# GNN edge-pipeline rework: activation function for SMU, tie-sum PSUM layout, Pool wait placement and Vector self-waits

A Trainium2 kernel in raw Bass, reviewed for correctness before it was run.

## The reference

~~~python
import numpy as np
import jax
import jax.numpy as jnp
def _softmax(x, axis=-1):
    return jax.nn.softmax(x, axis=axis)
def _gelu(x):
    return jax.nn.gelu(x, approximate=True)
def _silu(x):
    return jax.nn.silu(x)
def _sigmoid(x):
    return jax.nn.sigmoid(x)
def _layernorm(x, axis=-1, eps=1e-05):
    m = jnp.mean(x, axis=axis, keepdims=True)
    v = jnp.var(x, axis=axis, keepdims=True)
    return (x - m) / jnp.sqrt(v + eps)
def _scatter_add(tgt, idx, src, axis=0):
    return tgt.at[idx].add(src)
def _segment_sum(src, seg, n):
    return jax.ops.segment_sum(src, seg, n)
kernel_name = 'mk_gnn_preln_d1_gnn_r8_4bba0d'
def setup_inputs(seed: int=0):
    np.random.seed(seed)
    _w = jnp.asarray
    def _rec_inputs():
        import jax
        import jax.numpy as jnp
        _gk = jax.random.key(seed)
        x = -0.000202 + 1 * jax.random.normal(jax.random.fold_in(_gk, 1), (12500, 128), jnp.float32)
        src = jax.random.randint(jax.random.fold_in(_gk, 2), (400000,), 0, 12500, jnp.int32)
        dst = jnp.minimum((12500 * jax.random.uniform(jax.random.fold_in(_gk, 3), (400000,)) ** 2.0).astype(jnp.int32), 99999)
        _o = jnp.argsort(dst, stable=True)
        src = src[_o]
        dst = dst[_o]
        edge_attr_20 = jax.random.uniform(jax.random.fold_in(_gk, 12), (400000, 20), jnp.float32, 0.0, 1)
        edge_weight = jax.random.uniform(jax.random.fold_in(_gk, 13), (400000,), jnp.float32, 0.0, 0.999998)
        return (x, src, dst, edge_attr_20, edge_weight)
    x, src, dst, edge_attr_20, edge_weight = _rec_inputs()
    def _L0_gnn_setup():
        import jax, jax.numpy as jnp
        import numpy as np
        from jax.scipy.special import erf
        N_NODES = 6250
        N_EDGES = 100000
        N_BASIS = 128
        N_RBF = 20
        N_FILT = 128
        def smu(x, alpha=0.01, mu=2.5):
            return ((1 + alpha) * x + (1 - alpha) * x * erf(mu * (1 - alpha) * x)) / 2
        key = jax.random.key(seed)
        ks = jax.random.split(key, 16)
        x = jax.random.normal(ks[0], (N_NODES, N_BASIS), dtype=jnp.float32)
        f_ij = jax.random.uniform(ks[1], (N_EDGES, N_RBF), dtype=jnp.float32)
        rcut_ij = jax.random.uniform(ks[2], (N_EDGES,), dtype=jnp.float32)
        idx_i = jnp.sort(jax.random.randint(ks[3], (N_EDGES,), 0, N_NODES))
        idx_j = jax.random.randint(ks[4], (N_EDGES,), 0, N_NODES)
        s = lambda n: 1.0 / np.sqrt(n)
        W_in2f = jax.random.normal(ks[5], (N_FILT, N_BASIS), dtype=jnp.float32) * s(N_BASIS)
        W_f1 = jax.random.normal(ks[6], (N_FILT, N_RBF), dtype=jnp.float32) * s(N_RBF)
        b_f1 = jnp.zeros((N_FILT,), jnp.float32)
        W_f2 = jax.random.normal(ks[7], (N_FILT, N_FILT), dtype=jnp.float32) * s(N_FILT)
        b_f2 = jnp.zeros((N_FILT,), jnp.float32)
        W_o1 = jax.random.normal(ks[8], (N_BASIS, N_FILT), dtype=jnp.float32) * s(N_FILT)
        b_o1 = jnp.zeros((N_BASIS,), jnp.float32)
        W_o2 = jax.random.normal(ks[9], (N_BASIS, N_BASIS), dtype=jnp.float32) * s(N_BASIS)
        b_o2 = jnp.zeros((N_BASIS,), jnp.float32)
        return dict(x=x, f_ij=f_ij, rcut_ij=rcut_ij, idx_i=idx_i, idx_j=idx_j, W_in2f=W_in2f, W_f1=W_f1, b_f1=b_f1, W_f2=W_f2, b_f2=b_f2, W_o1=W_o1, b_o1=b_o1, W_o2=W_o2, b_o2=b_o2)
    _L0_gnn_all = _L0_gnn_setup()
    _L0_gnn_in = {k: v for k, v in _L0_gnn_all.items() if k in ('W_in2f', 'W_f1', 'b_f1', 'W_f2', 'b_f2', 'W_o1', 'b_o1', 'W_o2', 'b_o2')}
    del _L0_gnn_all
    return {'x': x, 'src': src, 'dst': dst, 'edge_attr_20': edge_attr_20, 'edge_weight': edge_weight, 'L0_gnn_W_in2f': _L0_gnn_in['W_in2f'], 'L0_gnn_W_f1': _L0_gnn_in['W_f1'], 'L0_gnn_b_f1': _L0_gnn_in['b_f1'], 'L0_gnn_W_f2': _L0_gnn_in['W_f2'], 'L0_gnn_b_f2': _L0_gnn_in['b_f2'], 'L0_gnn_W_o1': _L0_gnn_in['W_o1'], 'L0_gnn_b_o1': _L0_gnn_in['b_o1'], 'L0_gnn_W_o2': _L0_gnn_in['W_o2'], 'L0_gnn_b_o2': _L0_gnn_in['b_o2']}
def reference(x, src, dst, edge_attr_20, edge_weight, L0_gnn_W_in2f, L0_gnn_W_f1, L0_gnn_b_f1, L0_gnn_W_f2, L0_gnn_b_f2, L0_gnn_W_o1, L0_gnn_b_o1, L0_gnn_W_o2, L0_gnn_b_o2):
    import jax
    import jax.numpy as jnp
    def _L0_gnn_ref(x, f_ij, rcut_ij, idx_i, idx_j, W_in2f, W_f1, b_f1, W_f2, b_f2, W_o1, b_o1, W_o2, b_o2):
        import jax, jax.numpy as jnp
        import numpy as np
        from jax.scipy.special import erf
        N_NODES = 6250
        N_EDGES = 100000
        N_BASIS = 128
        N_RBF = 20
        N_FILT = 128
        def smu(x, alpha=0.01, mu=2.5):
            return ((1 + alpha) * x + (1 - alpha) * x * erf(mu * (1 - alpha) * x)) / 2
        h = x @ W_in2f.T
        Wij = smu(f_ij @ W_f1.T + b_f1) @ W_f2.T + b_f2
        Wij = Wij * rcut_ij[:, None]
        x_ij = h[idx_j] * Wij
        agg = jax.ops.segment_sum(x_ij, idx_i, num_segments=h.shape[0])
        out = smu(agg @ W_o1.T + b_o1) @ W_o2.T + b_o2
        return out
    h = jnp.maximum(_layernorm(x, axis=-1), 0.0)
    x = x + _L0_gnn_ref(h, edge_attr_20, edge_weight, src, dst, L0_gnn_W_in2f, L0_gnn_W_f1, L0_gnn_b_f1, L0_gnn_W_f2, L0_gnn_b_f2, L0_gnn_W_o1, L0_gnn_b_o1, L0_gnn_W_o2, L0_gnn_b_o2)
    return x
_drawn_inputs = setup_inputs
def setup_inputs(seed=0):
    import zlib
    import numpy as np
    out = dict(_drawn_inputs(seed))
    spreads = {'L0_gnn_b_f1': (0.0, 0.1),
     'L0_gnn_b_f2': (0.0, 0.1),
     'L0_gnn_b_o1': (0.0, 0.1),
     'L0_gnn_b_o2': (0.0, 0.1)}
    factors = {}
    for name, (base, spread) in spreads.items():
        noise = np.random.default_rng([zlib.crc32(name.encode()), seed]).standard_normal(out[name].shape)
        drawn = base * np.exp(spread * noise) if base else spread * noise
        out[name] = jnp.asarray(drawn.astype(out[name].dtype))
    for name, factor in factors.items():
        out[name] = (out[name] * factor).astype(out[name].dtype)
    return out
~~~

## The kernel before

This version failed with a data race:

~~~text
PsumBankConflict: PSUM bank conflict (core 0): PE WRITE(p_tie) and the earlier DVE READ(p_tie) both use PSUM bank 6, partitions 0-31, and nothing orders them: the earlier instruction is DVE instruction #262 and engine PE is only synchronized with DVE instructions through #260. Two engines may not access one 2048-byte PSUM bank within the same 32-partition quadrant at the same time, reads included and whether or not their bytes overlap (here partitions 0-127 on DVE and 0-127 on PE): the bank is one single-ported RAM per partition and the hardware does not arbitrate. On trn2 the NEFF runs to completion and NRT reports TRAINIUM_NC_ERROR_TYPE_PSUM_COLLISION (NRT_EXEC_COMPLETED_WITH_ERR, code 1004), a colliding read can return corrupted data and a colliding Activation or DVE write is mostly dropped; measured for every pairing of a PE write, an Activation read or write and a DVE read or write in one block, clean across quadrants and across banks. Order the two with a semaphore wait, or put them on different banks. (neuron-cc's scheduler fences such pairs, in a pass concourse does not run; Tile serializes the accesses to each PSUM bank.)
[cut]
~~~

~~~python
import numpy as np
import concourse.bass as bass
from concourse import mybir
from contextlib import ExitStack
F32, BF16, I32 = mybir.dt.float32, mybir.dt.bfloat16, mybir.dt.int32
ALU = mybir.AluOpType
ACT = mybir.ActivationFunctionType
LANES = 128
TILES_U = 4
UNIT = LANES * TILES_U
UNITS_P = 2
PAIR = UNIT * UNITS_P
TILES_P = TILES_U * UNITS_P
BODY = 4
TABLES = TILES_P
NODE_P = 125
NODE_G = 4
SMU_C = 1.01 / 0.99
SMU_W = 0.99 / 2
SMU_S = 2.5 * 0.99
EPS = 1e-5
class Count:
    def __init__(self, base, per_iter=0, i=None):
        self.base, self.per_iter, self.i = base, per_iter, i
    def value(self, times=1, plus=0):
        fixed = self.base * times + plus
        return fixed if self.i is None else self.i * (self.per_iter * times) + fixed
def wait_for(eng, sem, at, times=1, plus=0):
    v = at.value(times, plus)
    if at.i is None and v <= 0:
        return
    eng.wait_ge(sem, v)
def build(nc, n_nodes, n_edges, F, R, t):
    n_units = n_edges // UNIT
    n_pairs = n_units // UNITS_P
    n_tiles = n_edges // LANES
    n_iter = n_units // BODY
    node_tiles = n_nodes // NODE_P
    node_groups = node_tiles // NODE_G
    rows = n_nodes + LANES
    h_table = nc.dram_tensor("h_table", [n_nodes, F], F32, kind="Internal")
    tables = [nc.dram_tensor(f"sum_table{k}", [rows, F], F32, kind="Internal") for k in range(TABLES)]
    ctx = ExitStack()
    with ctx:
        def sb(name, shape, dt=F32):
            return ctx.enter_context(nc.sbuf_tensor(name, shape, dt))
        def ps(name, shape, dt=F32):
            return ctx.enter_context(nc.psum_tensor(name, shape, dt))
        def sem(name):
            return ctx.enter_context(nc.semaphore(name))
        ident = sb("ident", [LANES, LANES])
        ones_bf = sb("ones_bf", [LANES, LANES], BF16)
        zero_rows = sb("zero_rows", [LANES, 2 * F])
        tie_weight = sb("tie_weight", [LANES, 1])
        tie_limit = sb("tie_limit", [LANES, 1])
        lane = sb("lane", [LANES, 1])
        eps = sb("eps", [LANES, 1])
        w_in = sb("w_in", [F, F])
        w_f1 = sb("w_f1", [LANES, F])
        w_f2 = sb("w_f2", [F, F])
        w_o1 = sb("w_o1", [F, F])
        w_o2 = sb("w_o2", [F, F])
        b_o1 = sb("b_o1", [F, 1])
        b_o1s = sb("b_o1s", [F, 1])
        b_o2 = sb("b_o2", [LANES, F])
        b_f2 = sb("b_f2", [1, 3, F])
        b_f2_part = sb("b_f2_part", [1, 3, F], BF16)
        b_f2_rows = sb("b_f2_rows", [LANES, TILES_U, F], BF16)
        x_all = sb("x_all", [NODE_P, node_tiles, F])
        mean_var = sb("mean_var", [NODE_P, node_tiles, 2])
        stats = sb("stats", [NODE_P, node_tiles, 6])
        rstd = sb("rstd", [NODE_P, node_tiles])
        shift = sb("shift", [NODE_P, node_tiles])
        hn = sb("hn", [NODE_P, 2, NODE_G, F])
        hT = sb("hT", [F, 2, NODE_G, NODE_P])
        h_out = sb("h_out", [NODE_P, 2, NODE_G, F])
        src_i = sb("src_i", [LANES, n_tiles], I32)
        dst_i = sb("dst_i", [LANES, n_tiles + TILES_P], I32)
        META = 3
        meta = sb("meta", [LANES, META, n_tiles])
        meta_p = sb("meta_p", [LANES, 2, META, TILES_P])
        dst_p = sb("dst_p", [LANES, 2, TILES_P], I32)
        attr = sb("attr", [LANES, 2, PAIR])
        src_bc = sb("src_bc", [LANES, 2, PAIR], I32)
        hg = sb("hg", [LANES, 2, TILES_P, F])
        y_sb = sb("y_sb", [LANES, 2, TILES_P, F])
        row_idx = sb("row_idx", [LANES, 2, TILES_P], I32)
        erf = sb("erf", [F, 2, UNIT])
        act1 = sb("act1", [F, 2, UNIT])
        same = sb("same", [LANES, 2, TILES_U, LANES])
        msg = sb("msg", [LANES, 2, TILES_U, F])
        redirect = sb("redirect", [LANES, TILES_U])
        p_z = [ps(f"p_z{v}", [LANES, UNIT]) for v in range(2)]
        p_w = [ps(f"p_w{v}", [LANES, TILES_U, F]) for v in range(2)]
        p_y = [ps(f"p_y{v}", [LANES, TILES_U, F]) for v in range(2)]
        p_tie = ps("p_tie", [LANES, 2, TILES_U])
        s_ld = sem("s_ld")
        s_meta = sem("s_meta")
        s_zero = sem("s_zero")
        s_pool = sem("s_pool")
        s_dve = sem("s_dve")
        s_bf2 = sem("s_bf2")
        s_act = sem("s_act")
        s_hn, s_hT, s_hTs, s_hm, s_ho = (sem(n) for n in ("s_hn", "s_hT", "s_hTs", "s_hm", "s_ho"))
        s_hst = [sem(f"s_hst{b}") for b in range(2)]
        s_a_done = sem("s_a_done")
        s_attr = [sem(f"s_attr{q}") for q in range(2)]
        s_srcbc = [sem(f"s_srcbc{q}") for q in range(2)]
        s_hg = [sem(f"s_hg{q}") for q in range(2)]
        s_scat = [sem(f"s_scat{k}") for k in range(TABLES)]
        s_z, s_erf, s_smu, s_w, s_msg, s_same, s_y, s_ysb, s_idx, s_rot = (
            sem(n) for n in ("s_z", "s_erf", "s_smu", "s_w", "s_msg", "s_same", "s_y", "s_ysb", "s_idx", "s_rot"))
        s_dst = sem("s_dst")
        s_metap = sem("s_metap")
        s_red = sem("s_red")
        s_tab = [sem(f"s_tab{b}") for b in range(2)]
        s_ot = [sem(f"s_ot{b}") for b in range(2)]
        s_sum, s_aT, s_aTs, s_u, s_oe, s_os, s_om, s_of, s_ub, s_acc = (
            sem(n) for n in ("s_sum", "s_aT", "s_aTs", "s_u", "s_oe", "s_os", "s_om", "s_of", "s_ub", "s_acc"))
        N_LD = 10
        x_view = t["x"].rearrange("(p n) f -> p n f", p=NODE_P)
        h_view = h_table[:, :].rearrange("(p n) f -> p n f", p=NODE_P)
        out_view = t["out"].rearrange("(p n) f -> p n f", p=NODE_P)
        tab_view = [tb[0:n_nodes, :].rearrange("(p n) f -> p n f", p=NODE_P) for tb in tables]
        tab_in = [hg, y_sb]
        block = ctx.enter_context(nc.Block())
        @block.sync
        def _(sp):
            sp.dma_start(x_all[:, :, :], x_view).then_inc(s_ld, 16)
            for dst, src in ((w_in[:, :], t["w_inT"]), (w_f2[:, :], t["w_f2T"]),
                             (w_o1[:, :], t["w_o1T"]), (w_o2[:, :], t["w_o2T"]),
                             (b_o1[:, :], t["b_o1"]), (b_f2[0:1, 0, :], t["b_f2"]),
                             (b_o2[:, :], t["b_o2"].partition_broadcast(LANES))):
                sp.dma_start(dst, src).then_inc(s_ld, 16)
            sp.wait_ge(s_pool, 1)
            sp.dma_start(w_f1[0:R, :], t["w_f1T"]).then_inc(s_ld, 16)
            sp.dma_start(w_f1[R:R + 1, :], t["b_f1"]).then_inc(s_ld, 16)
            sp.dma_start(src_i[:, :], t["src_col"]).then_inc(s_meta, 16)
            sp.dma_start(dst_i[:, 0:n_tiles], t["dst_col"]).then_inc(s_meta, 16)
            sp.dma_start(meta[:, 2, :], t["weight_col"]).then_inc(s_meta, 16)
            sp.wait_ge(s_dve, 3)
            for part in range(3):
                for k in range(TILES_U):
                    sp.dma_start(b_f2_rows[part:part + 1, k, :], b_f2_part[0:1, part, :]).then_inc(s_bf2, 16)
            with sp.Fori(0, node_groups) as g:
                sp.wait_ge(s_ho, g + 1)
                sp.dma_start(h_view[:, bass.ds(g * NODE_G, NODE_G), :],
                             h_out[:, 0, :, :]).then_inc(s_hst[0], 16)
                sp.wait_ge(s_hst[0], (g + 1) * 16)
                sp.sem_inc(s_a_done, 1)
            def load_pair(p, q):
                wait_for(sp, s_z, p, 2, -2)
                sp.dma_start(attr[0:R, q, :], t["attrT"][:, bass.ds(p.value() * PAIR, PAIR)]).then_inc(s_attr[q], 16)
                wait_for(sp, s_same, p, 2, -2)
                sp.dma_start(src_bc[:, q, :],
                             t["src"][:, bass.ds(p.value() * PAIR, PAIR)].partition_broadcast(LANES)).then_inc(s_srcbc[q], 16)
            sp.wait_ge(s_pool, 2)
            for q in range(2):
                load_pair(Count(q), q)
            with sp.Fori(1, n_iter) as i:
                for q in range(2):
                    load_pair(Count(q, 2, i), q)
            with sp.Fori(0, node_groups) as g:
                sp.wait_ge(s_of, g + 1)
                sp.dma_start(out_view[:, bass.ds(g * NODE_G, NODE_G), :], h_out[:, 0, :, :]).then_inc(s_ot[0], 16)
                sp.wait_ge(s_ot[0], (g + 1) * 16)
                sp.sem_inc(s_acc, 1)
        @block.gpsimd
        def _(pool):
            pool.memset(w_f1[:, :], 0.0).then_inc(s_pool, 1)
            pool.memset(attr[:, :, :], 1.0).then_inc(s_pool, 1)
            pool.memset(zero_rows[:, :], 0.0)
            pool.memset(ones_bf[:, :], 1.0)
            pool.memset(eps[:, :], EPS)
            pool.memset(b_f2_rows[:, :, :], 0.0)
            pool.iota(lane[:, :], pattern=[[0, 1]], base=0, channel_multiplier=1,
                      allow_small_or_imprecise_dtypes=True)
            pool.memset(dst_i[:, n_tiles:], 0)
            pool.memset(ident[:, :], 0.0).then_inc(s_pool, 1)
            pool.wait_ge(s_pool, 3)
            pool.affine_select(out=ident[:, :], in_=ident[:, :], compare_op=ALU.not_equal, fill=1.0, base=0,
                               pattern=[[-1, LANES]], channel_multiplier=1).then_inc(s_pool, 1)
            pool.wait_ge(s_pool, 4)
            for k, tb in enumerate(tables):
                whole = rows // (2 * LANES)
                flat = tb[0:whole * 2 * LANES, :].rearrange("(n p two) f -> p n (two f)", p=LANES, two=2)
                pool.dma_start(flat, zero_rows[:, :].unsqueeze(1).to_broadcast([LANES, whole, 2 * F])).then_inc(s_zero, 16)
                left = rows - whole * 2 * LANES
                if left:
                    pool.dma_start(tb[whole * 2 * LANES:rows, :], zero_rows[0:left, 0:F]).then_inc(s_zero, 16)
            pool.wait_ge(s_zero, 16 * TABLES * (2 if rows % (2 * LANES) else 1))
            pool.wait_ge(s_a_done, node_groups)
            def gather(p, q):
                wait_for(pool, s_dst, p, 1, 1)
                for k in range(TILES_P):
                    pool.wait_ge(s_pool, 4)
                    pool.indirect_dma_start(out=hg[:, q, k, :], out_offset=None, in_=h_table[:, :],
                                            in_offset=bass.IndirectOffsetOnAxis(ap=dst_p[:, q, k:k + 1], axis=0),
                                            ).then_inc(s_hg[q], 16)
            def scatter(p, q):
                for v in range(UNITS_P):
                    wait_for(pool, s_idx, p, 2, v + 1)
                    wait_for(pool, s_ysb, p, 2, v + 1)
                    for k in range(v * TILES_U, (v + 1) * TILES_U):
                        wait_for(pool, s_scat[k], p, 16)
                        pool.wait_ge(s_pool, 4)
                        pool.indirect_dma_start(out=tables[k][:, :],
                                                out_offset=bass.IndirectOffsetOnAxis(ap=row_idx[:, q, k:k + 1], axis=0),
                                                in_=y_sb[:, q, k, :], in_offset=None,
                                                compute_op=ALU.add).then_inc(s_scat[k], 16)
                    pool.sem_inc(s_rot, 1)
            gather(Count(0), 0)
            gather(Count(1), 1)
            scatter(Count(0), 0)
            with pool.Fori(1, n_iter) as i:
                gather(Count(0, 2, i), 0)
                scatter(Count(-1, 2, i), 1)
                gather(Count(1, 2, i), 1)
                scatter(Count(0, 2, i), 0)
            scatter(Count(n_pairs - 1), 1)
            for k in range(TABLES):
                pool.wait_ge(s_scat[k], 16 * n_pairs)
            with pool.Fori(0, node_groups) as g:
                pool.wait_ge(s_sum, g)
                for k in range(TABLES):
                    pool.dma_start(tab_in[k // 4][0:NODE_P, (k // 2) % 2, (k % 2) * 4:(k % 2) * 4 + 4, :],
                                   tab_view[k][:, bass.ds(g * NODE_G, NODE_G), :]).then_inc(s_tab[0], 16)
        @block.scalar
        def _(act):
            act.wait_ge(s_dve, 4)
            act.wait_ge(s_pool, 4)
            act.activation(rstd[:, :], mean_var[:, :, 1], ACT.Sqrt, bias=eps[0:NODE_P, :]).then_inc(s_act, 1)
            act.wait_ge(s_dve, 6)
            with act.Fori(0, node_groups) as g:
                act.wait_ge(s_hT, g)
                for k in range(NODE_G):
                    last = act.activation(hn[:, 0, k, :], x_all[:, bass.ds(g * NODE_G + k, 1), :].rearrange("p a f -> p (a f)"),
                                          ACT.Relu, bias=shift[:, bass.ds(g * NODE_G + k, 1)],
                                          scale=rstd[:, bass.ds(g * NODE_G + k, 1)])
                last.then_inc(s_hn, 1)
                act.wait_ge(s_hm, g + 1)
                act.wait_ge(s_a_done, g)
                act.copy(h_out[:, 0, :, :], p_w[0][0:NODE_P, :, :]).then_inc(s_ho, 1)
            def erf_of(n, v):
                wait_for(act, s_z, n, 1, 1)
                wait_for(act, s_smu, n, 1, -1)
                act.activation(erf[:, v, :], p_z[v][:, :], ACT.Erf, scale=SMU_S).then_inc(s_erf, 1)
            def rows_out(n, q, v):
                wait_for(act, s_y, n, 1, 1)
                wait_for(act, s_rot, n, 1, -1)
                act.copy(y_sb[:, q, v * TILES_U:(v + 1) * TILES_U, :], p_y[v][:, :, :]).then_inc(s_ysb, 1)
            def step(n, c, do_erf=True):
                if do_erf:
                    erf_of(n, c % 2)
                if n.i is not None or n.base >= 2:
                    rows_out(Count(n.base - 2, n.per_iter, n.i), ((c - 2) // 2) % 2, c % 2)
            for c in range(BODY):
                step(Count(c), c)
            with act.Fori(1, n_iter) as i:
                for c in range(BODY):
                    step(Count(c, BODY, i), c)
            for c in range(2):
                step(Count(n_units + c), c, do_erf=False)
            with act.Fori(0, node_groups) as g:
                act.wait_ge(s_u, g + 1)
                act.activation(erf[:, 0, 0:NODE_G * NODE_P], p_z[1][:, 0:NODE_G * NODE_P], ACT.Erf,
                               scale=SMU_S, bias=b_o1s[:, :]).then_inc(s_oe, 1)
        @block.vector
        def _(dve):
            dve.wait_ge(s_ld, 16 * N_LD)
            dve.wait_ge(s_pool, 4)
            dve.tensor_copy(b_f2_part[0:1, 0, :], b_f2[0:1, 0, :]).then_inc(s_dve, 1)
            dve.wait_ge(s_dve, 1)
            dve.tensor_tensor(b_f2[0:1, 1, :], b_f2[0:1, 0, :], b_f2_part[0:1, 0, :], ALU.subtract).then_inc(s_red, 1)
            dve.wait_ge(s_red, 1)
            dve.tensor_copy(b_f2_part[0:1, 1, :], b_f2[0:1, 1, :]).then_inc(s_dve, 1)
            dve.wait_ge(s_dve, 2)
            dve.tensor_tensor(b_f2[0:1, 2, :], b_f2[0:1, 1, :], b_f2_part[0:1, 1, :], ALU.subtract).then_inc(s_red, 1)
            dve.wait_ge(s_red, 2)
            dve.tensor_copy(b_f2_part[0:1, 2, :], b_f2[0:1, 2, :]).then_inc(s_dve, 1)
            for n in range(node_tiles):
                last = dve.bn_stats(stats[:, n, :], x_all[:, n, :])
            last.then_inc(s_red, 1)
            dve.wait_ge(s_red, 3)
            for n in range(node_tiles):
                last = dve.bn_aggr(mean_var[:, n, :], stats[:, n, :])
            last.then_inc(s_dve, 1)
            dve.wait_ge(s_act, 1)
            dve.reciprocal(rstd[:, :], rstd[:, :]).then_inc(s_dve, 1)
            dve.wait_ge(s_dve, 5)
            dve.scalar_tensor_tensor(shift[:, :], mean_var[:, :, 0], -1.0, rstd[:, :], ALU.mult, ALU.mult).then_inc(s_dve, 1)
            dve.tensor_scalar(w_f2[:, :], w_f2[:, :], SMU_W, None, ALU.mult)
            dve.tensor_scalar(w_o2[:, :], w_o2[:, :], SMU_W, None, ALU.mult)
            dve.tensor_scalar(b_o1s[:, :], b_o1[:, :], SMU_S, None, ALU.mult)
            dve.tensor_scalar(tie_limit[:, :].bitcast(I32), lane[:, :], -1.0, 190.0, ALU.mult, ALU.add).then_inc(s_red, 1)
            dve.wait_ge(s_red, 4)
            dve.tensor_scalar(tie_weight[:, :].bitcast(I32), tie_limit[:, :].bitcast(I32), 23, None,
                              ALU.logical_shift_left).then_inc(s_red, 1)
            dve.wait_ge(s_red, 5)
            dve.tensor_scalar(tie_limit[:, :], tie_weight[:, :], 2.5, None, ALU.mult)
            dve.tensor_scalar(lane[:, :], lane[:, :], float(n_nodes), None, ALU.add).then_inc(s_red, 1)
            dve.wait_ge(s_red, 6)
            dve.wait_ge(s_meta, 48)
            dve.tensor_copy(meta[:, 0, :], src_i[:, :])
            dve.tensor_scalar(meta[:, 1, :], src_i[:, :], -1.0, lane[:, :], ALU.mult, ALU.add).then_inc(s_dve, 1)
            dve.wait_ge(s_dve, 7)
            with dve.Fori(0, node_groups) as g:
                dve.wait_ge(s_hT, g + 1)
                dve.wait_ge(s_hm, g)
                dve.tensor_copy(hT[:, 0, :, :], p_y[0][:, :, 0:NODE_P]).then_inc(s_hTs, 1)
            dve.wait_ge(s_ho, node_groups)
            dve.tensor_tensor(x_all[:, :, :], x_all[:, :, :],
                              b_o2[0:NODE_P, :].unsqueeze(1).to_broadcast([NODE_P, node_tiles, F]), ALU.add)
            def pair_meta(p, q):
                dve.tensor_copy(meta_p[:, q, :, :], meta[:, :, bass.ds(p.value() * TILES_P, TILES_P)]).then_inc(s_metap, 1)
                wait_for(dve, s_metap, p, 1, 1)
            def pair_dst(p, q):
                dve.tensor_copy(dst_p[:, q, :], dst_i[:, bass.ds(p.value() * TILES_P, TILES_P)]).then_inc(s_dst, 1)
            def same_source(n, p, q, v):
                cols = slice(v * TILES_U, (v + 1) * TILES_U)
                if v == 0:
                    wait_for(dve, s_srcbc[q], Count(p.base // 2, p.per_iter // 2, p.i), 16, 16)
                wait_for(dve, s_y, n, 1, -1)
                dve.tensor_tensor(same[:, v, :, :],
                                  src_bc[:, q, v * UNIT:(v + 1) * UNIT].rearrange("p (k e) -> p k e", k=TILES_U),
                                  meta_p[:, q, 0, cols].unsqueeze(2).to_broadcast([LANES, TILES_U, LANES]),
                                  ALU.is_equal).then_inc(s_same, 1)
            def smu(n, v):
                wait_for(dve, s_erf, n, 1, 1)
                wait_for(dve, s_w, n, 1, -1)
                dve.scalar_tensor_tensor(act1[:, v, :], erf[:, v, :], SMU_C, p_z[v][:, :], ALU.add, ALU.mult).then_inc(s_smu, 1)
            def message(n, p, q, v):
                wait_for(dve, s_w, n, 1, 1)
                if v == 0:
                    wait_for(dve, s_hg[q], Count(p.base // 2, p.per_iter // 2, p.i), 16 * TILES_P, 16 * TILES_P)
                wait_for(dve, s_y, n, 1, -1)
                for k in range(TILES_U):
                    kk = v * TILES_U + k
                    last = dve.scalar_tensor_tensor(msg[:, v, k, :], p_w[v][:, k, :], meta_p[:, q, 2, kk:kk + 1],
                                                    hg[:, q, kk, :], ALU.mult, ALU.mult)
                last.then_inc(s_msg, 1)
            def row_numbers(n, q, v):
                cols = slice(v * TILES_U, (v + 1) * TILES_U)
                wait_for(dve, s_y, n, 1, 1)
                wait_for(dve, s_rot, n, 1, -1)
                dve.scalar_tensor_tensor(redirect[:, :], p_tie[:, v, :], tie_limit[:, :], meta_p[:, q, 1, cols],
                                         ALU.is_gt, ALU.mult).then_inc(s_red, 1)
                wait_for(dve, s_red, n, 1, 7)
                dve.tensor_tensor(row_idx[:, q, cols], redirect[:, :], meta_p[:, q, 0, cols], ALU.add).then_inc(s_idx, 1)
            def step(i, c, base, new=True):
                def unit(back):
                    return Count(base + c - back, BODY if i is not None else 0, i)
                def pair(back):
                    return Count((base + c - back) // 2, 2 if i is not None else 0, i)
                q0, q1, q2 = ((c - b) // 2 % 2 for b in range(3))
                v0, v1, v2 = ((c - b) % 2 for b in range(3))
                if new and c % 2 == 0:
                    pair_meta(pair(0), q0)
                if new:
                    same_source(unit(0), pair(0), q0, v0)
                    smu(unit(0), v0)
                if i is not None or 1 <= base + c <= n_units:
                    message(unit(1), pair(1), q1, v1)
                if new and c % 2 == 0 and not (i is None and base + c + 2 >= n_units):
                    pair_dst(pair(-2), (q0 + 1) % 2)
                if i is not None or base + c >= 2:
                    row_numbers(unit(2), q2, v2)
            dve.tensor_copy(dst_p[:, 0, :], dst_i[:, 0:TILES_P]).then_inc(s_dst, 1)
            for c in range(BODY):
                step(None, c, 0)
            with dve.Fori(1, n_iter) as i:
                for c in range(BODY):
                    step(i, c, 0)
            for c in range(2):
                step(None, c, n_units, new=False)
            acc = msg[0:NODE_P, 0, :, :]
            act1n = act1[:, 0, 0:NODE_G * NODE_P]
            zb = act1[:, 1, 0:NODE_G * NODE_P]
            with dve.Fori(0, node_groups) as g:
                dve.wait_ge(s_tab[0], (g + 1) * (16 * TABLES))
                dve.wait_ge(s_aT, g)
                for k in range(1, TABLES):
                    prev = tab_in[0][0:NODE_P, 0, 0:4, :] if k == 1 else acc
                    ins = dve.tensor_tensor(acc, prev, tab_in[k // 4][0:NODE_P, (k // 2) % 2, (k % 2) * 4:(k % 2) * 4 + 4, :], ALU.add)
                    ins.then_inc(s_ub, 1)
                    dve.wait_ge(s_ub, g * (TABLES - 1) + k)
                dve.sem_inc(s_sum, 1)
                dve.wait_ge(s_aT, g + 1)
                dve.wait_ge(s_u, g)
                dve.tensor_copy(hT[:, 0, :, :], p_y[0][:, :, 0:NODE_P]).then_inc(s_aTs, 1)
                dve.wait_ge(s_oe, g + 1)
                dve.tensor_scalar(zb, p_z[1][:, 0:NODE_G * NODE_P], b_o1[:, :], None, ALU.add).then_inc(s_oe, 0) if False else \
                    dve.tensor_scalar(zb, p_z[1][:, 0:NODE_G * NODE_P], b_o1[:, :], None, ALU.add).then_inc(s_red, 1)
                dve.wait_ge(s_red, g + (6 + n_units + 1))
                dve.wait_ge(s_om, g)
                dve.scalar_tensor_tensor(act1n, erf[:, 0, 0:NODE_G * NODE_P], SMU_C, zb, ALU.add, ALU.mult).then_inc(s_os, 1)
                dve.wait_ge(s_om, g + 1)
                dve.wait_ge(s_acc, g)
                dve.tensor_tensor(h_out[:, 0, :, :], p_w[0][0:NODE_P, :, :], x_all[:, bass.ds(g * NODE_G, NODE_G), :],
                                  ALU.add).then_inc(s_of, 1)
        @block.tensor
        def _(pe):
            pe.wait_ge(s_ld, 16 * N_LD)
            pe.wait_ge(s_pool, 4)
            with pe.Fori(0, node_groups) as g:
                pe.wait_ge(s_hn, g + 1)
                pe.wait_ge(s_hTs, g)
                for k in range(NODE_G):
                    last = pe.transpose(p_y[0][:, k, 0:NODE_P], hn[:, 0, k, :], ident[0:NODE_P, 0:NODE_P])
                last.then_inc(s_hT, 1)
                pe.wait_ge(s_hTs, g + 1)
                pe.wait_ge(s_ho, g)
                for k in range(NODE_G):
                    last = pe.matmul(p_w[0][0:NODE_P, k, :], hT[:, 0, k, :], w_in[:, :], start=True, stop=True)
                last.then_inc(s_hm, 1)
            pe.wait_ge(s_hTs, node_groups)
            pe.wait_ge(s_ho, node_groups)
            pe.wait_ge(s_dve, 7)
            pe.wait_ge(s_bf2, 16 * 3 * TILES_U)
            def filter1(n, p, q, v):
                if v == 0:
                    wait_for(pe, s_attr[q], Count(p.base // 2, p.per_iter // 2, p.i), 16, 16)
                wait_for(pe, s_smu, n, 1, -1)
                pe.matmul(p_z[v][:, :], w_f1[:, :], attr[:, q, v * UNIT:(v + 1) * UNIT], start=True, stop=True).then_inc(s_z, 1)
            def filter2(n, v):
                wait_for(pe, s_smu, n, 1, 1)
                wait_for(pe, s_msg, n, 1, -1)
                pe.matmul(p_w[v][:, :, :], ones_bf[:, :], b_f2_rows[:, :, :], start=True, stop=False)
                for k in range(TILES_U):
                    last = pe.matmul(p_w[v][:, k, :], act1[:, v, k * LANES:(k + 1) * LANES], w_f2[:, :],
                                     start=False, stop=(k == TILES_U - 1))
                last.then_inc(s_w, 1)
            def sum_same(n, v):
                wait_for(pe, s_msg, n, 1, 1)
                wait_for(pe, s_same, n, 1, 1)
                wait_for(pe, s_idx, n, 1, -1)
                wait_for(pe, s_ysb, n, 1, -1)
                for k in range(TILES_U):
                    pe.matmul(p_tie[:, v, k:k + 1], same[:, v, k, :], tie_weight[:, :], start=True, stop=True)
                    last = pe.matmul(p_y[v][:, k, :], same[:, v, k, :], msg[:, v, k, :], start=True, stop=True)
                last.then_inc(s_y, 1)
            def step(i, c, base, new=True):
                def unit(back):
                    return Count(base + c - back, BODY if i is not None else 0, i)
                if new:
                    filter1(unit(0), Count((base + c) // 2, 2 if i is not None else 0, i), c // 2 % 2, c % 2)
                if i is not None or 1 <= base + c <= n_units:
                    filter2(unit(1), (c - 1) % 2)
                if i is not None or base + c >= 2:
                    sum_same(unit(2), c % 2)
            for c in range(BODY):
                step(None, c, 0)
            with pe.Fori(1, n_iter) as i:
                for c in range(BODY):
                    step(i, c, 0)
            for c in range(2):
                step(None, c, n_units, new=False)
            pe.wait_ge(s_ysb, n_units)
            with pe.Fori(0, node_groups) as g:
                pe.wait_ge(s_sum, g + 1)
                pe.wait_ge(s_aTs, g)
                for k in range(NODE_G):
                    last = pe.transpose(p_y[0][:, k, 0:NODE_P], msg[0:NODE_P, 0, k, :], ident[0:NODE_P, 0:NODE_P])
                last.then_inc(s_aT, 1)
                pe.wait_ge(s_aTs, g + 1)
                pe.wait_ge(s_os, g)
                pe.matmul(p_z[1][:, 0:NODE_G * NODE_P], w_o1[:, :], hT[:, 0, :, :], start=True, stop=True).then_inc(s_u, 1)
                pe.wait_ge(s_os, g + 1)
                pe.wait_ge(s_of, g)
                for k in range(NODE_G):
                    last = pe.matmul(p_w[0][0:NODE_P, k, :], act1[:, 0, k * NODE_P:(k + 1) * NODE_P], w_o2[:, :],
                                     start=True, stop=True)
                last.then_inc(s_om, 1)
def kernel(**inputs):
    import concourse.bacc as bacc
    from concourse.bass_utils import run_bass_kernel_spmd as run
    x = np.asarray(inputs["x"])
    n_nodes, F = x.shape
    attr = np.asarray(inputs["edge_attr_20"])
    n_edges, R = attr.shape
    padded = -(-n_edges // (BODY * UNIT)) * (BODY * UNIT)
    def pad(a):
        out = np.zeros((padded,) + a.shape[1:], a.dtype)
        out[:n_edges] = a
        return out
    def col(a):
        return np.ascontiguousarray(pad(np.asarray(a)).reshape(-1, LANES).T)
    g = {k[len("L0_gnn_"):]: np.asarray(v) for k, v in inputs.items() if k.startswith("L0_gnn_")}
    arrays = {
        "x": np.ascontiguousarray(x),
        "attrT": np.ascontiguousarray(pad(attr).T),
        "src": pad(np.asarray(inputs["src"])).reshape(1, -1),
        "src_col": col(inputs["src"]),
        "dst_col": col(inputs["dst"]),
        "weight_col": col(inputs["edge_weight"]),
        "w_inT": np.ascontiguousarray(g["W_in2f"].T),
        "w_f1T": np.ascontiguousarray(g["W_f1"].T),
        "w_f2T": np.ascontiguousarray(g["W_f2"].T),
        "w_o1T": np.ascontiguousarray(g["W_o1"].T),
        "w_o2T": np.ascontiguousarray(g["W_o2"].T),
        "b_f1": g["b_f1"].reshape(1, F),
        "b_f2": g["b_f2"].reshape(1, F),
        "b_o1": g["b_o1"].reshape(F, 1),
        "b_o2": g["b_o2"].reshape(1, F),
    }
    nc = bacc.Bacc("TRN2", target_bir_lowering=False, num_devices=1)
    t = {k: nc.dram_tensor(f"in_{k}", a.shape, mybir.dt.from_np(a.dtype), kind="ExternalInput").ap()
         for k, a in arrays.items()}
    t["out"] = nc.dram_tensor("out", (n_nodes, F), F32, kind="ExternalOutput").ap()
    build(nc, n_nodes, padded, F, R, t)
    r = run(nc, [{f"in_{k}": a for k, a in arrays.items()}], core_ids=[0])
    return r.results[0]["out"]
~~~

## The change

The change gives the tie sums of alternate units a PSUM bank each, so the Tensor engine can write one unit's ties while the Vector engine reads the other's. SMU is recast as a scaled GELU plus a small linear term, with the scale folded into the second weight matrices. On the Pool queue, the scatter's waits are gathered before the rotation signal and the DMAs follow it, which removes a constant wait before each indirect DMA. `redirect` is double-buffered, and the metadata buffer is refilled only after the index computation that read it has finished.

~~~diff
--- before.py
+++ after.py
@@ -14,11 +14,11 @@
 BODY = 4
 TABLES = TILES_P
 NODE_P = 125
 NODE_G = 4
-SMU_C = 1.01 / 0.99
-SMU_W = 0.99 / 2
-SMU_S = 2.5 * 0.99
+SMU_S = 2.5 * 0.99 * 2 ** 0.5
+SMU_W = 0.99 / SMU_S
+SMU_L = 0.01 / SMU_W
 EPS = 1e-5
 class Count:
     def __init__(self, base, per_iter=0, i=None):
         self.base, self.per_iter, self.i = base, per_iter, i
@@ -84,17 +84,17 @@
         src_bc = sb("src_bc", [LANES, 2, PAIR], I32)
         hg = sb("hg", [LANES, 2, TILES_P, F])
         y_sb = sb("y_sb", [LANES, 2, TILES_P, F])
         row_idx = sb("row_idx", [LANES, 2, TILES_P], I32)
-        erf = sb("erf", [F, 2, UNIT])
+        gelu = sb("gelu", [F, 2, UNIT])
         act1 = sb("act1", [F, 2, UNIT])
         same = sb("same", [LANES, 2, TILES_U, LANES])
         msg = sb("msg", [LANES, 2, TILES_U, F])
-        redirect = sb("redirect", [LANES, TILES_U])
+        redirect = sb("redirect", [LANES, 2, TILES_U])
         p_z = [ps(f"p_z{v}", [LANES, UNIT]) for v in range(2)]
         p_w = [ps(f"p_w{v}", [LANES, TILES_U, F]) for v in range(2)]
         p_y = [ps(f"p_y{v}", [LANES, TILES_U, F]) for v in range(2)]
-        p_tie = ps("p_tie", [LANES, 2, TILES_U])
+        p_tie = [ps(f"p_tie{v}", [LANES, UNIT]) for v in range(2)]
         s_ld = sem("s_ld")
         s_meta = sem("s_meta")
         s_zero = sem("s_zero")
         s_pool = sem("s_pool")
@@ -107,10 +107,11 @@
         s_attr = [sem(f"s_attr{q}") for q in range(2)]
         s_srcbc = [sem(f"s_srcbc{q}") for q in range(2)]
         s_hg = [sem(f"s_hg{q}") for q in range(2)]
         s_scat = [sem(f"s_scat{k}") for k in range(TABLES)]
-        s_z, s_erf, s_smu, s_w, s_msg, s_same, s_y, s_ysb, s_idx, s_rot = (
-            sem(n) for n in ("s_z", "s_erf", "s_smu", "s_w", "s_msg", "s_same", "s_y", "s_ysb", "s_idx", "s_rot"))
+        s_z, s_gelu, s_smu, s_w, s_msg, s_same, s_y, s_ysb, s_idx, s_rot = (
+            sem(n) for n in ("s_z", "s_gelu", "s_smu", "s_w", "s_msg", "s_same", "s_y", "s_ysb", "s_idx", "s_rot"))
+        s_go = sem("s_go")
         s_dst = sem("s_dst")
         s_metap = sem("s_metap")
         s_red = sem("s_red")
         s_tab = [sem(f"s_tab{b}") for b in range(2)]
@@ -191,10 +192,10 @@
             pool.wait_ge(s_zero, 16 * TABLES * (2 if rows % (2 * LANES) else 1))
             pool.wait_ge(s_a_done, node_groups)
             def gather(p, q):
                 wait_for(pool, s_dst, p, 1, 1)
+                pool.sem_inc(s_go, 1)
                 for k in range(TILES_P):
-                    pool.wait_ge(s_pool, 4)
                     pool.indirect_dma_start(out=hg[:, q, k, :], out_offset=None, in_=h_table[:, :],
                                             in_offset=bass.IndirectOffsetOnAxis(ap=dst_p[:, q, k:k + 1], axis=0),
                                             ).then_inc(s_hg[q], 16)
             def scatter(p, q):
@@ -202,14 +203,14 @@
                     wait_for(pool, s_idx, p, 2, v + 1)
                     wait_for(pool, s_ysb, p, 2, v + 1)
                     for k in range(v * TILES_U, (v + 1) * TILES_U):
                         wait_for(pool, s_scat[k], p, 16)
-                        pool.wait_ge(s_pool, 4)
+                    pool.sem_inc(s_rot, 1)
+                    for k in range(v * TILES_U, (v + 1) * TILES_U):
                         pool.indirect_dma_start(out=tables[k][:, :],
                                                 out_offset=bass.IndirectOffsetOnAxis(ap=row_idx[:, q, k:k + 1], axis=0),
                                                 in_=y_sb[:, q, k, :], in_offset=None,
                                                 compute_op=ALU.add).then_inc(s_scat[k], 16)
-                    pool.sem_inc(s_rot, 1)
             gather(Count(0), 0)
             gather(Count(1), 1)
             scatter(Count(0), 0)
             with pool.Fori(1, n_iter) as i:
@@ -240,31 +241,31 @@
                 last.then_inc(s_hn, 1)
                 act.wait_ge(s_hm, g + 1)
                 act.wait_ge(s_a_done, g)
                 act.copy(h_out[:, 0, :, :], p_w[0][0:NODE_P, :, :]).then_inc(s_ho, 1)
-            def erf_of(n, v):
+            def gelu_of(n, v):
                 wait_for(act, s_z, n, 1, 1)
                 wait_for(act, s_smu, n, 1, -1)
-                act.activation(erf[:, v, :], p_z[v][:, :], ACT.Erf, scale=SMU_S).then_inc(s_erf, 1)
+                act.activation(gelu[:, v, :], p_z[v][:, :], ACT.Gelu, scale=SMU_S).then_inc(s_gelu, 1)
             def rows_out(n, q, v):
                 wait_for(act, s_y, n, 1, 1)
                 wait_for(act, s_rot, n, 1, -1)
                 act.copy(y_sb[:, q, v * TILES_U:(v + 1) * TILES_U, :], p_y[v][:, :, :]).then_inc(s_ysb, 1)
-            def step(n, c, do_erf=True):
-                if do_erf:
-                    erf_of(n, c % 2)
+            def step(n, c, do_gelu=True):
+                if do_gelu:
+                    gelu_of(n, c % 2)
                 if n.i is not None or n.base >= 2:
                     rows_out(Count(n.base - 2, n.per_iter, n.i), ((c - 2) // 2) % 2, c % 2)
             for c in range(BODY):
                 step(Count(c), c)
             with act.Fori(1, n_iter) as i:
                 for c in range(BODY):
                     step(Count(c, BODY, i), c)
             for c in range(2):
-                step(Count(n_units + c), c, do_erf=False)
+                step(Count(n_units + c), c, do_gelu=False)
             with act.Fori(0, node_groups) as g:
                 act.wait_ge(s_u, g + 1)
-                act.activation(erf[:, 0, 0:NODE_G * NODE_P], p_z[1][:, 0:NODE_G * NODE_P], ACT.Erf,
+                act.activation(gelu[:, 0, 0:NODE_G * NODE_P], p_z[1][:, 0:NODE_G * NODE_P], ACT.Gelu,
                                scale=SMU_S, bias=b_o1s[:, :]).then_inc(s_oe, 1)
         @block.vector
         def _(dve):
             dve.wait_ge(s_ld, 16 * N_LD)
@@ -311,8 +312,9 @@
             dve.wait_ge(s_ho, node_groups)
             dve.tensor_tensor(x_all[:, :, :], x_all[:, :, :],
                               b_o2[0:NODE_P, :].unsqueeze(1).to_broadcast([NODE_P, node_tiles, F]), ALU.add)
             def pair_meta(p, q):
+                wait_for(dve, s_idx, p, 2, -2)
                 dve.tensor_copy(meta_p[:, q, :, :], meta[:, :, bass.ds(p.value() * TILES_P, TILES_P)]).then_inc(s_metap, 1)
                 wait_for(dve, s_metap, p, 1, 1)
             def pair_dst(p, q):
                 dve.tensor_copy(dst_p[:, q, :], dst_i[:, bass.ds(p.value() * TILES_P, TILES_P)]).then_inc(s_dst, 1)
@@ -325,11 +327,11 @@
                                   src_bc[:, q, v * UNIT:(v + 1) * UNIT].rearrange("p (k e) -> p k e", k=TILES_U),
                                   meta_p[:, q, 0, cols].unsqueeze(2).to_broadcast([LANES, TILES_U, LANES]),
                                   ALU.is_equal).then_inc(s_same, 1)
             def smu(n, v):
-                wait_for(dve, s_erf, n, 1, 1)
+                wait_for(dve, s_gelu, n, 1, 1)
                 wait_for(dve, s_w, n, 1, -1)
-                dve.scalar_tensor_tensor(act1[:, v, :], erf[:, v, :], SMU_C, p_z[v][:, :], ALU.add, ALU.mult).then_inc(s_smu, 1)
+                dve.scalar_tensor_tensor(act1[:, v, :], p_z[v][:, :], SMU_L, gelu[:, v, :], ALU.mult, ALU.add).then_inc(s_smu, 1)
             def message(n, p, q, v):
                 wait_for(dve, s_w, n, 1, 1)
                 if v == 0:
                     wait_for(dve, s_hg[q], Count(p.base // 2, p.per_iter // 2, p.i), 16 * TILES_P, 16 * TILES_P)
@@ -342,12 +344,12 @@
             def row_numbers(n, q, v):
                 cols = slice(v * TILES_U, (v + 1) * TILES_U)
                 wait_for(dve, s_y, n, 1, 1)
                 wait_for(dve, s_rot, n, 1, -1)
-                dve.scalar_tensor_tensor(redirect[:, :], p_tie[:, v, :], tie_limit[:, :], meta_p[:, q, 1, cols],
+                dve.scalar_tensor_tensor(redirect[:, v, :], p_tie[v][:, 0:TILES_U], tie_limit[:, :], meta_p[:, q, 1, cols],
                                          ALU.is_gt, ALU.mult).then_inc(s_red, 1)
                 wait_for(dve, s_red, n, 1, 7)
-                dve.tensor_tensor(row_idx[:, q, cols], redirect[:, :], meta_p[:, q, 0, cols], ALU.add).then_inc(s_idx, 1)
+                dve.tensor_tensor(row_idx[:, q, cols], redirect[:, v, :], meta_p[:, q, 0, cols], ALU.add).then_inc(s_idx, 1)
             def step(i, c, base, new=True):
                 def unit(back):
                     return Count(base + c - back, BODY if i is not None else 0, i)
                 def pair(back):
@@ -388,13 +390,12 @@
                 dve.wait_ge(s_aT, g + 1)
                 dve.wait_ge(s_u, g)
                 dve.tensor_copy(hT[:, 0, :, :], p_y[0][:, :, 0:NODE_P]).then_inc(s_aTs, 1)
                 dve.wait_ge(s_oe, g + 1)
-                dve.tensor_scalar(zb, p_z[1][:, 0:NODE_G * NODE_P], b_o1[:, :], None, ALU.add).then_inc(s_oe, 0) if False else \
-                    dve.tensor_scalar(zb, p_z[1][:, 0:NODE_G * NODE_P], b_o1[:, :], None, ALU.add).then_inc(s_red, 1)
+                dve.tensor_scalar(zb, p_z[1][:, 0:NODE_G * NODE_P], b_o1[:, :], None, ALU.add).then_inc(s_red, 1)
                 dve.wait_ge(s_red, g + (6 + n_units + 1))
                 dve.wait_ge(s_om, g)
-                dve.scalar_tensor_tensor(act1n, erf[:, 0, 0:NODE_G * NODE_P], SMU_C, zb, ALU.add, ALU.mult).then_inc(s_os, 1)
+                dve.scalar_tensor_tensor(act1n, zb, SMU_L, gelu[:, 0, 0:NODE_G * NODE_P], ALU.mult, ALU.add).then_inc(s_os, 1)
                 dve.wait_ge(s_om, g + 1)
                 dve.wait_ge(s_acc, g)
                 dve.tensor_tensor(h_out[:, 0, :, :], p_w[0][0:NODE_P, :, :], x_all[:, bass.ds(g * NODE_G, NODE_G), :],
                                   ALU.add).then_inc(s_of, 1)
@@ -435,9 +436,9 @@
                 wait_for(pe, s_same, n, 1, 1)
                 wait_for(pe, s_idx, n, 1, -1)
                 wait_for(pe, s_ysb, n, 1, -1)
                 for k in range(TILES_U):
-                    pe.matmul(p_tie[:, v, k:k + 1], same[:, v, k, :], tie_weight[:, :], start=True, stop=True)
+                    pe.matmul(p_tie[v][:, k:k + 1], same[:, v, k, :], tie_weight[:, :], start=True, stop=True)
                     last = pe.matmul(p_y[v][:, k, :], same[:, v, k, :], msg[:, v, k, :], start=True, stop=True)
                 last.then_inc(s_y, 1)
             def step(i, c, base, new=True):
                 def unit(back):
~~~

## The check

The check is the build for the chip, then a run in the instruction-level simulator with its race detector on. The run must end, and the outputs must be finite and agree with the reference within bounds. The ways it can end:

A. it passes
B. a data race: two accesses to the same memory (SBUF, PSUM or DRAM) that nothing orders, a PSUM bank conflict among them
C. a semaphore race: a wait that different increments can meet, or an increment or clear that is not ordered with a wait and can change what the wait sees
D. deadlock or hang: instructions wait on each other for ever, whether the build finds the cycle, the simulator stops, or the run times out
E. NaN or inf turns up in an output or on the way
F. wrong values: finite, but they differ from the reference by more than the check allows
G. a read of memory that was never written or still holds another tile's data, or an access out of bounds
H. the build refuses the kernel: no space, an operand or instruction that the hardware rules do not allow, or a check of the builder such as low-precision accumulation
I. the chip stops the program with an error

## The review, before the run

With 12500 nodes and 401408 padded edges there are 784 units, 392 pairs, 196 loop bodies and 25 node groups.

**PSUM.**
- `p_z`, `p_w`, `p_y` and `p_tie` each have two 2 KiB tensors, which is exactly eight banks.
- The old conflict was PE writing unit n+1's ties while DVE read unit n's in the same bank. Parities now use different banks.
- For reuse of a bank, `sum_same(n)` has `wait_for(pe, s_idx, n, 1, -1)`, so units through n-2 have finished. `s_idx` comes from the add that follows the `s_red` wait on the PSUM read, so the read is over.
- `p_z`: `filter1` waits for `s_smu` of n-2, and `smu` waits for `s_gelu`, so the ACT and DVE reads are ordered too.
- `p_w` is guarded by `s_msg`, and `p_y` by `s_ysb`.
- Single-column `start=True` matmuls in one bank clear bits and not data. None of them accumulates, so this is safe.

**Moved `s_rot`.** This is the place that deserves the least trust.
- `y_sb` and `row_idx` slots repeat every four units. Writers of unit n wait for `s_rot >= n-1`, so Pool has signalled unit n-2.
- That signal now precedes unit n-2's DMAs, but it follows `wait_for(pool, s_scat[k], p, 16)` for the same four tables. With unit n-2 in pair p-1, the wait requires 16(p-1), so unit n-4's scatters have landed.
- Example: unit 4 needs `s_rot >= 3`. Unit 2 signals only after `s_scat[0..3] >= 16`, so unit 0 has been read. The early signal is sound.

**Gathers.**
- Removing `wait_ge(s_pool, 4)` loses no ordering, because Pool had already passed that wait. Nothing waits on `s_go`.
- `pair_dst` for pair p follows both messages of pair p-2, which waited for all 128 `s_hg` counts. `hg`, `dst_p` and the semaphore are therefore free, and no partial increments mix.
- The last copy, for pair 392, reads the eight padding columns that Pool zeroed.

**New self-wait.** `wait_for(dve, s_idx, p, 2, -2)` at step 2p needs units through 2p-3. Those were issued by step 2p-1, so there is no deadlock. It also covers the `redirect[:, v, :]` reuse.

**Progress.** DVE step 5 needs gather 2, which follows scatter 0 and needs idx 0 and 1 from steps 2 and 3. Scatter 1 needs idx 3 from step 5, after gather 2. Later trips repeat this pattern. Tail bounds cover units 782 and 783 once each.

**Loads.** `attr` and `src_bc` refill after `s_z` and `s_same` reach 2p-2, so one DMA per slot is in flight.

**Final phase.**
- Pool waits for all `s_scat` counts before reading the tables. `hg` is free through idx 784.
- `s_tab` steps by 128 per group, `s_ub` by 7, and `s_red` starts from 6+784. All match.
- `hT`, `msg`, `act1`, `p_z[1]`, `p_w[0]` and `h_out` are closed by `s_u`, `s_aT`, `s_om`, `s_os`, `s_of` and `s_acc`.

**Indices.** Lane weights are 2^(63-lane). Without an earlier equal source the sum is below 2w, and with one it is at least 3w, so 2.5w separates them. Redirected rows are n_nodes+lane, at most 12627 of 12628, and unique within a DMA.

**Numerics.** With s = 2.475·√2, gelu(sx) = sx(1+erf(2.475x))/2. Multiplying by 0.99/s and adding 0.01x gives 0.505x + 0.495x·erf(2.475x), which is SMU. `SMU_L * SMU_W` is 0.01, and `b_o1s` carries the same scale. A tanh-style GELU would still err by only about 1e-4 after scaling. Both SMU calls pass `mult, add` with at most one PSUM input. Padded edges have zero weight.

**Residual doubt.** The steady-state loop, the accumulating scatters and the final phase lie beyond where the earlier run stopped. Run length is also unproven.

A 0.77, B 0.07, C 0.03, D 0.04, E 0.01, F 0.04, G 0.01, H 0.02, I 0.01

Forecast: A

## The result

The version passed the check.

## Why

The earlier run decides one point. It stopped because a PE write of `p_tie` and an earlier DVE read of it used the same bank, with nothing ordering the two. This version passes, so the conflict is gone. The other points rest on the code, and no run with just one of them left out is shown.

**Tie sums.** `p_tie = [ps(f"p_tie{v}", [LANES, UNIT]) for v in range(2)]` makes each tensor 2048 bytes per partition. With `p_z`, `p_w` and `p_y` that is exactly eight banks. In `sum_same(n)`, `wait_for(pe, s_idx, n, 1, -1)` means units 0 to n-2 are finished. It never covered unit n-1, so it could not protect a shared bank. It does protect a bank whose previous user is unit n-2. The increment also comes late enough: the `s_idx` add follows `wait_for(dve, s_red, n, 1, 7)`, which waits for the PSUM read. Splitting the tensor without giving each half a bank could have kept the conflict (not run). Each tie column is a single `start=True` matmul. The Trainium skill's page PSUM — Partial Sum Buffer says such a start clears status bits and not data, so earlier columns survive.

**Early `s_rot`.** Writers of unit n in `y_sb` and `row_idx` wait for `s_rot >= n-1`, so Pool has signalled unit n-2. If unit n is in pair p, unit n-2 is in pair p-1. Its signal follows four waits of `wait_for(pool, s_scat[k], p, 16)` that require 16(p-1). Those mean unit n-4, the previous user of the slot, has fully landed. Placed above those waits, the signal by itself would not show that unit n-4's scatters have finished (not run).

**`meta_p`.** A slot is refilled two pairs later. The last reader is the add of unit 2p-3, which DVE issues at step 2p-1. `wait_for(dve, s_idx, p, 2, -2)` at step 2p waits for exactly that add. A constant one higher would wait for unit 2p-2, which DVE issues later in the same step, and DVE would wait on itself.

**`redirect`.** Reuse of either buffer by unit n needs the add of unit n-2 to be finished. The `s_y >= n+1` wait in `row_numbers` gives this, because PE passed `s_idx >= n-1` before that `sum_same`. The `s_rot` wait gives it again through Pool's own `s_idx` wait.

**Removed waits.** Pool had already passed `pool.wait_ge(s_pool, 4)` before the gathers, so dropping the repeats loses no order. `s_go` has no waiter.

**Scatter.** Each table has at most one accumulating DMA in flight. Redirected rows keep indices distinct within a DMA. The weights 2^(63-lane) put a first occurrence below 2w and a repeat at 3w or more, on either side of 2.5w.

**Numerics.** With s = 2.475·√2, `SMU_W` times gelu(sx) is 0.495x(1+erf(2.475x)). `SMU_L * SMU_W` adds 0.01x, which gives the reference SMU. Both calls use `ALU.mult, ALU.add` with `gelu` as the added operand. Keeping the old `add, mult` order would have multiplied gelu by z + `SMU_L`. `b_o1s` is scaled by the new `SMU_S`.

The evidence does not settle whether the new self-wait, the second `redirect` buffer or the moved signal was needed. Several edits came together, and only the PSUM conflict is shown to have failed. The margin of the numerical check is not printed.

## On a chip

The Trainium skill's page ScalarE: Activation LUTs says the chip evaluates an activation from piecewise cubic tables with a per-function error budget, so the size of the chip's GELU error in the final output is open. The accumulating indirect scatters under real DMA timing have not been run on a chip either; nothing shown covers that.

## The review in hindsight

The forecast was right. Two steps decided it. The first set `wait_for(pe, s_idx, n, 1, -1)` against the reuse distance of each `p_tie` bank. The second followed the early `s_rot` signal back through the `s_scat` waits to unit n-4, with unit 4 as a worked example.

One reason was incomplete. The review says of the new self-wait: "It also covers the `redirect[:, v, :]` reuse." That holds while `pair_meta` runs, but the two drain steps call `step(None, c, n_units, new=False)` and skip it.

With 784 units, the last `pair_meta` is at step 782 and waits for `s_idx >= 780`, so that wait shows only units 0 to 779 finished. Units 782 and 783 reuse the buffers of units 780 and 781.

They are safe for another reason, already in the code: `wait_for(dve, s_y, n, 1, 1)` follows a PE wait on `s_idx >= n-1`. The conclusion stood, but the cited line does not carry the last two units.

## What to carry to other kernels

When a buffer is split by parity to cure a PSUM conflict between two engines, check that each half has its own bank (or its own 32-partition quadrant) and that the writer's wait reaches the previous user of that half; between two engines, overlap within a bank and quadrant is not judged by bytes. When a slot-free signal moves ahead of DMA issues, name the transfer that last used the slot and find the completion wait that still precedes the signal. Check the drain steps of a software pipeline separately, since a wait inside a skipped helper is absent there.
